# A change to a kernel

A Trainium2 kernel in raw Bass. Each change is traced through the code before it is run; then its result is given, and at the end why.

## The inputs

From the reference program:

~~~python
kernel_name = 'mk_vit_tower_cls_d1_tok_img768_r4_8ad60f'
~~~

The reference program's inputs, by name, type and shape:

~~~text
x: float32 [64, 3, 224, 224]
cls_tok: float32 [1, 1, 192]
L0_tok_W: float32 [192, 768]
L0_tok_b: float32 [192]
L0_attn_W_in: float32 [192, 768]
L0_attn_conv_w: float32 [4, 384, 384]
L0_attn_conv_b: float32 [384]
L0_attn_W_x: float32 [384, 32]
L0_attn_W_dt: float32 [384, 384]
L0_attn_b_dt: float32 [384]
L0_attn_A_log: float32 [384, 16]
L0_attn_D: float32 [384]
L0_attn_W_out: float32 [384, 192]
L0_attn_gamma: float32 [192]
L0_attn_beta: float32 [192]
L0_ffn_switch_w: float32 [192, 8]
L0_ffn_switch_b: float32 [8]
L0_ffn_w1: float32 [8, 192, 768]
L0_ffn_b1: float32 [8, 768]
L0_ffn_w2: float32 [8, 768, 192]
L0_ffn_b2: float32 [8, 192]
~~~

## The kernel

This version passes the check below. Parts that the changes do not touch are left out, as marked.

~~~python
from contextlib import ExitStack
import concourse.bass as bass
from concourse import mybir
F32 = mybir.dt.float32
I32 = mybir.dt.int32
BF16 = mybir.dt.bfloat16
U32 = mybir.dt.uint32
ALU = mybir.AluOpType
ACT = mybir.ActivationFunctionType
AX = mybir.AxisListType
ds = bass.ds
P = 128
IMAGES = 64
PAIRS = IMAGES // 2
PATCHES = 196
L = PATCHES + 1
TOK = IMAGES * L
N2 = 2 * L
H0 = 99
HSTEP = L - H0
DIM = 192
# ... lines 22 to 25 left out
MB = INNER // P
NS = 16
# ... lines 28 to 43 left out
SP = 4
NG = NS // SP
NQ = P // 32
UNITS = MB * NG
# ... lines 48 to 54 stand in the diff
ARENA = 43800
W_HI = FF + FF // 2
W_DOWN = KF * DIM
def need(eng, sem, count):
    if not isinstance(count, int) or count > 0:
        eng.wait_ge(sem, count)
def build(nc, x, cls_tok, tok_w, tok_b, w_inx, w_zlo, w_zhi, conv_w, conv_b, w_x, w_dt, b_dt, a_log, d_skip, w_out, gamma,
          beta, sw_w, sw_b, w_pack, b2, out):
# ... lines 63 to 69 stand in the diff
        def sem(name):
# ... lines 71 to 78 left out
        pick = sb("pick", [P, 2 * NG, P], BF16)
# ... lines 80 to 113 left out
        ob = carve(H0, 4, DIM)
        t_lo = carve(P, 2, L + 3)
        t_hi = carve(P, 2, L + 3)
        xz = [carve(P, 2 * MB, N2) for _ in range(2)]
        spv = carve(P, MB, N2)
# ... lines 119 to 125 stand in the diff
        y = carve(P, MB, N2)
        hb_at = at[0]
        hb = [carve(P, NQ, N2) for _ in range(BUFS)]
# ... lines 129 to 133 left out
        rs1, rs2, rs3 = (carve(H0, 4) for _ in range(3))
        nb1, nb2, nb3 = (carve(H0, 4) for _ in range(3))
# ... lines 136 to 157 left out
        before = carve(H0, H0)
# ... lines 159 to 184 left out
        banks = ctx.enter_context(nc.psum_tensor("banks", [P, 8 * 512], F32))
# ... lines 186 to 207 left out
        s_h = sem("h_ready")
# ... lines 209 to 213 left out
        s_trf_copied = sem("front_transposes_copied")
        s_gmm = sem("front_product_done")
        s_gev = sem("front_product_copied")
        s_x = sem("x_ready")
# ... lines 218 to 222 left out
        s_cb = sem("c_spread")
        s_spa = sem("softplus_abs")
        s_spe = sem("softplus_exp")
        s_spt = sem("softplus_rounded")
        s_spc = sem("softplus_rest")
        s_spl = sem("softplus_ln")
        s_spd = sem("softplus_sum")
# ... lines 230 to 235 left out
        s_cc = sem("c_copied")
        s_pow = [sem(f"deviation_ready{i}") for i in range(3)]
        s_var = [sem(f"variance_ready{i}") for i in range(3)]
        s_ddu = sem("delta_du_stored")
        s_rep = [sem(f"delta_du_spread{m}") for m in range(MB)]
        s_oev = sem("out_product_copied")
        s_dx = sem("skip_product_done")
        s_onorm = sem("out_normalised")
# ... lines 244 to 248 left out
        s_rs2 = sem("rstd2_ready")
# ... lines 250 to 258 left out
        s_trb_copied = sem("back_transposes_copied")
        s_lgmm = sem("logits_product_done")
        s_lg = sem("logits_ready")
# ... lines 262 to 289 left out
        s_put = [sem(f"tile_rows_stored{i}") for i in range(2)]
# ... lines 291 to 299 stand in the diff
            r = g % 2
# ... lines 301 to 305 left out
        def _(sp):
# ... lines 307 to 319 left out
            def load_patches(n):
                need(sp, s_tokmm, 2 * n)
                sp.dma_start(patches[:, :, :, 1:L], x[ds(n, 1)].rearrange("o p k b n -> (o p) k b n")
                             if not isinstance(n, int) else x[n]).then_inc(s_patch, 16)
            def store_rows(n, r):
                sp.wait_ge(s_rows, n + 1)
                t = rows_dram[ds(n * N2, N2), :].rearrange("(b t) d -> t b d", b=2)
                v = rows[r].rearrange("p (b f) d -> p b f d", f=2)
                sp.dma_start(t[0:H0], v[:, :, 0, :]).then_inc(s_stored[r], 16)
                sp.dma_start(t[H0:L], v[1:H0, :, 1, :]).then_inc(s_stored[r], 16)
# ... lines 330 to 367 stand in the diff
            sp.dma_start(slot_id, slot_dram.rearrange("(p c) o -> p (c o)", p=P)).then_inc(s_slot, 16)
            def load_expert(k, g):
# ... lines 370 to 372 left out
                sp.dma_start(wp[g], w_pack[ds(e, 1)].rearrange("o p n -> (o p) n")).then_inc(s_w[g], 16)
                sp.dma_start(b2r[g], b2[ds(e, 1), :].rearrange("o n -> (o n)").partition_broadcast(P)).then_inc(s_w[g], 16)
            sp.wait_ge(s_tex, 1)
# ... lines 376 to 394 left out
        def _(pool):
# ... lines 396 to 401 left out
            def rstd(n, which):
# ... lines 403 to 412 left out
            def times_c(n, r, u):
                pool.wait_ge(s_scan, 2 * (UNITS * n + u + 1))
                pool.wait_ge(s_cc, NG * n + u % NG + 1)
                v = hb[u % BUFS]
# ... lines 417 to 423 stand in the diff
                need(pool, s_stored[r], 16 * (n - r))
                pool.tensor_tensor(rows[r][:, :, 0:DIM], h[r][:, :, :], bet[:, :].unsqueeze(1).to_broadcast([H0, 4, DIM]),
                                   ALU.add).then_inc(s_hbeta, 1)
            def apply_gamma(n):
                pool.wait_ge(s_onorm, n + 1)
                pool.tensor_tensor(ob[:, :, :], ob[:, :, :], gam[:, :].unsqueeze(1).to_broadcast([H0, 4, DIM]),
                                   ALU.mult).then_inc(s_gam, 1)
            def add_residual(n, r):
# ... lines 432 to 494 stand in the diff
            pool.memset(before, 1.0).then_inc(s_pool0, 1)
# ... lines 496 to 559 left out
        def _(act):
# ... lines 561 to 563 left out
            act.activation(neg_a[:, :], neg_a[:, :], ACT.Copy, scale=-1.0).then_inc(s_nega, 1)
            def decays(n, k):
                m, g = k // (2 * NG), k // 2 % NG
                if k % (2 * NG) == 0:
                    act.wait_ge(s_rep[m], REP * (n + 1))
                need(act, s_scan, 2 * UNITS * n + k - 1)
# ... lines 570 to 576 stand in the diff
            def normalise(n, dst, src, rs, nb, s_rs, s_out, cs):
                if cs[0] == 0:
# ... lines 579 to 583 left out
            def front_norm(n, r):
                need(act, s_trf, 2 * n)
                normalise(n, lambda c: hn[:, c, :], lambda c: h[r][:, c, :], rs1, nb1, s_rs1, s_hn, range(4))
            def copy_out(n, o, b):
# ... lines 588 to 597 stand in the diff
                          range(4))
# ... lines 599 to 616 stand in the diff
                        need(act, s_du, n - 1)
                    ins = act.activation(xz[r][:, t, :], src, ACT.Identity, bias=cb[:, t:t + 1])
# ... lines 619 to 634 left out
                ins.then_inc(s_gev, 1)
            def middle_bc(n, r):
# ... lines 637 to 649 stand in the diff
                need(act, s_ddu, DDU * n)
                act.activation(du[:, :, :], spe[:, :, :], ACT.Ln, bias=1.0).then_inc(s_spl, 1)
            def copy_back_t(n, o, b):
# ... lines 653 to 733 stand in the diff
                need(act, s_scat[r], 16 * 8 * ((t - r) // 2) if isinstance(t, int) else 64 * (t - r))
                act.activation(sidx[r], desti[:, ds(t * 8, 8)], ACT.Copy)
                act.activation(sval[r], ids[:, ds(t * 8, 8)], ACT.Copy).then_inc(s_dest[r], 1)
# ... lines 737 to 770 left out
        def _(pe):
# ... lines 772 to 782 left out
            def tok(n, o, b):
# ... lines 784 to 791 left out
            def front_t(n, o, b):
                pe.wait_ge(s_hn, n + 1)
                v = kbank(FT[b], o)
                for f in (1, 0):
                    c = f * HSTEP
# ... lines 797 to 804 stand in the diff
                    pe.matmul(v[:, 0:N2], v_lo[:, k, c], t_lo[:, :, k:k + L], start=(k == 0), stop=False)
# ... lines 806 to 826 stand in the diff
            def spread_b(n, r, u):
                if u == 0:
# ... lines 829 to 837 stand in the diff
                    need(pe, s_yev, MB * n + m)
                    pe.wait_ge(s_x, n + 1)
                    pe.matmul(ps_y[:, 0:N2], skip[:, m, :], xz[r][:, m, :], start=True, stop=False,
                              skip_group_check=True).then_inc(s_dx, 1)
                pe.wait_ge(s_mulp, UNITS * n + u + 1)
                for q in range(NQ):
                    mm = pe.matmul(ps_y[q * 32:(q + 1) * 32, 0:N2], gather_q[:, :], hb[u % BUFS][:, q, :], start=False,
                                   stop=(g == NG - 1), skip_group_check=True)
                mm.then_inc(s_ysum, 1)
# ... lines 847 to 853 stand in the diff
                        mm = pe.matmul(v[0:H0, f * DIM:(f + 1) * DIM], y[:, k, c:c + H0], wout[:, k, :], start=(k == 0),
                                       stop=(k == MB - 1))
# ... lines 856 to 862 stand in the diff
                    mm = pe.transpose(v[0:DLO, (2 + f) * H0:(3 + f) * H0], src[:, P:DIM], ident[0:H0, 0:H0])
                mm.then_inc(s_trb, 1)
            def router(n, o):
                pe.wait_ge(s_trb_copied, 2 * (n + 1))
                for c in range(4):
                    v = kbank(ROUTE, o)[0:H0, c * E:(c + 1) * E]
# ... lines 869 to 1023 stand in the diff
# ... lines 1024 to 1027 left out
            pe.wait_ge(s_lg, PAIRS)
# ... lines 1029 to 1088 left out
        def _(dve):
# ... lines 1090 to 1109 left out
            dve.memset(pick[:, :, :], 0.0).then_inc(s_pick, 1)
# ... lines 1111 to 1118 left out
            for m in range(MB):
                ins = dve.tensor_scalar(skip[:, m, :], ident[:, :], dsk[:, m:m + 1], None, ALU.mult)
            ins.then_inc(s_dve0, 1)
            def embed(n, r, b):
                if b == 0:
                    need(dve, s_hbeta, n - 1)
                dve.wait_ge(s_tokmm, 2 * n + b + 1)
                dve.tensor_tensor(h[r][:, 2 * b:2 * b + 2, :], kbank(TOKS[b], r)[0:H0, 0:2 * DIM].rearrange(
                    "p (f d) -> p f d", f=2), tok_bias[:, :, :], ALU.add).then_inc(s_h, 1)
            def stats(n, src, st, mv, s_in, count, s_rs, s_st, s_mv):
                need(dve, s_rs, n)
# ... lines 1130 to 1138 left out
            def front_stats(n, r):
                stats(n, lambda c: h[r][:, c, :], st1, mv1, s_h, 2 * (n + 1), s_rs1, s_st1, s_mv1)
            def bx(n, u):
                m = u // NG
                if u % NG == 0:
# ... lines 1144 to 1150 stand in the diff
                if k % 2 == 0:
                    dve.wait_ge(s_bx, UNITS * n + k // 2 + 1)
                v = hb[k // 2 % BUFS].rearrange("p q t -> p (q t)")[:, k % 2 * 2 * N2:(k % 2 + 1) * 2 * N2]
                dve.tensor_tensor_scan(v, decay[k % 2], v, 0.0, ALU.mult, ALU.add).then_inc(s_scan, 1)
            def last_bc(n, r):
                v = slice(P - 2 * NS, P)
                dve.wait_ge(s_bcmid, n + 1)
                dve.tensor_tensor(bc3[r][v], bcf[v], bc3[r][v], ALU.subtract).then_inc(s_bc3, 1)
            def take_y(n, r, m):
# ... lines 1160 to 1164 left out
            def out_stats(n):
                stats(n, lambda c: ob[:, c, :], st2, mv2, s_oev, 2 * (n + 1), s_rs2, s_st2, s_mv2)
            def row_stats(n, r):
                stats(n, lambda c: rows[r][:, c, 0:DIM], st3, mv3, s_h2, n + 1, s_rs3, s_st3, s_mv3)
            def take_logits(n, o):
                dve.wait_ge(s_lgmm, n + 1)
                dve.tensor_tensor(logits[:, ds(4 * n, 4), :], kbank(ROUTE, o)[0:H0, 0:4 * E].rearrange(
                    "p (c e) -> p c e", c=4), swb[:, :].unsqueeze(1).to_broadcast([H0, 4, E]), ALU.add).then_inc(s_lg, 1)
            def softplus_t(n):
# ... lines 1174 to 1228 stand in the diff
# ... lines 1229 to 1434 left out
~~~

## The check

Each version is built for the chip and then run in the instruction-level simulator with its race detector on. The run must end, and the outputs must be finite and agree with the reference within bounds. A version can fail by a data race, a semaphore race, a deadlock, NaN or inf, wrong values, a read of memory that it has not written, or a refusal by the build. The simulator fills memory that was never written with NaN and refuses most reads of bytes that still belong to an earlier tile.

## Change 1, to the kernel above

~~~diff
--- before.py
+++ after.py
@@ -48,7 +48,7 @@
 BUFS = 6
 LAG = 3
 REP = 16 * SP
-DDU = 16 * MB * NQ
+DDU = 16 * MB
 PIECES = (0, 2, 3)
 POOL0 = 5
 POOL_SET = 8 + 2 * GRING
@@ -63,7 +63,7 @@
     rows_dram = nc.dram_tensor("rows_scratch", (TOK, 2 * DIM), F32, kind="Internal").ap()
     slot_dram = nc.dram_tensor("slot_scratch", (SLOTS, 1), I32, kind="Internal").ap()
     gate_dram = nc.dram_tensor("gate_scratch", (TOK, 2), F32, kind="Internal").ap()
-    ddu_dram = nc.dram_tensor("delta_du_scratch", (2, MB, 32, 2, NQ, N2), F32, kind="Internal").ap()
+    ddu_dram = nc.dram_tensor("delta_du_scratch", (2, MB, NQ, 32, 2 * N2), F32, kind="Internal").ap()
     with ExitStack() as ctx:
         def sb(name, shape, dt=F32):
             return ctx.enter_context(nc.sbuf_tensor(name, shape, dt))
@@ -119,7 +119,7 @@
         spe = carve(P, MB, N2)
         ddu = carve(P, MB, 2, N2)
         delta, du = ddu[:, :, 0, :], ddu[:, :, 1, :]
-        rep = [carve(P, 2, NQ, N2) for _ in range(MB)]
+        rep = [carve(P, NQ, 2, N2) for _ in range(MB)]
         bcf = carve(P, N2)
         c_rep = [carve(P, NG, N2) for _ in range(2)]
         bc3 = [carve(P, L).bitcast(BF16) for _ in range(2)]
@@ -291,9 +291,11 @@
         CLEAR = 5
         CONSTS = 20
         BC, DT, Z = MB, MB + 1, 2 * MB + 1
-        OUT, BT, ROUTE = 3, 20, 22
-        TOKS, FT, CS = (10, 11), (16, 17), (14, 15, 18, 19)
         K_OF = (0, 1, 2, 5, 6, 7, 8, 9, 12, 13)
+        MADE = (1, 2, 3, 4, 5, 6, 7, 8, 9, 10)
+        TAKEN = (1, 2, 3, 4, 5, 6, 7, 8, 9, 10)
+        OUT, TOKS, FT = (3, 4), (10, 11), (16, 17)
+        BT, CS, ROUTE = (20, 21), (14, 15, 18, 19), 22
         def kbank(k, odd):
             return ps_k2[(k + odd) % 2]
         def hidden_part(g, f):
@@ -330,38 +332,37 @@
             def store_ddu(n, r):
                 sp.wait_ge(s_du, n + 1)
                 for m in range(MB):
-                    for q in range(NQ):
-                        sp.dma_start(ddu_dram[r, m, :, :, q, :], ddu[q * 32:(q + 1) * 32, m]).then_inc(s_ddu, 16)
+                    sp.dma_start(ddu_dram[r, m].rearrange("q c x -> (q c) x"),
+                                 ddu[:, m].rearrange("p c t -> p (c t)")).then_inc(s_ddu, 16)
                 sp.wait_ge(s_ddu, DDU * (n + 1))
                 sp.wait_ge(s_clsrow, 16)
             def load_rep(n, r, m):
                 need(sp, s_scan, 2 * UNITS * (n - 1) + 2 * NG * (m + 1))
                 for j in range(SP):
-                    sp.dma_start(rep[m][j * 32:(j + 1) * 32], ddu_dram[r, m]).then_inc(s_rep[m], 16)
-            def body(i, r, front, tok):
-                if tok:
+                    sp.dma_start(rep[m][j * 32:(j + 1) * 32].rearrange("p q c t -> p q (c t)"),
+                                 ddu_dram[r, m].rearrange("q c x -> c q x")).then_inc(s_rep[m], 16)
+            def body(i, r, on):
+                o = 1 - r
+                if 2 in on:
                     load_patches(i + 2)
-                load_rep(i, r, 2)
-                if front:
-                    store_ddu(i + 1, 1 - r)
-                    load_rep(i + 1, 1 - r, 0)
-                    load_rep(i + 1, 1 - r, 1)
-                if not isinstance(i, int) or i >= 1:
-                    store_rows(i - 1, 1 - r)
+                if 0 in on:
+                    load_rep(i, r, 2)
+                if 1 in on:
+                    store_ddu(i + 1, o)
+                if 1 in on:
+                    load_rep(i + 1, o, 0)
+                if 1 in on:
+                    load_rep(i + 1, o, 1)
+                if -1 in on:
+                    store_rows(i - 1, o)
             sp.wait_ge(s_dve0, 1)
-            load_patches(0)
-            load_patches(1)
-            store_ddu(0, 0)
-            load_rep(0, 0, 0)
-            load_rep(0, 0, 1)
-            for i in range(4):
-                body(i, i % 2, True, True)
+            for i in range(-2, 4):
+                body(i, i % 2, range(-i, PAIRS - i))
             with sp.Fori(4, PAIRS - 3, 2) as i:
-                body(i, 0, True, True)
-                body(i + 1, 1, True, True)
-            body(PAIRS - 2, 0, True, False)
-            body(PAIRS - 1, 1, False, False)
-            store_rows(PAIRS - 1, 1)
+                body(i, 0, range(-4, 4))
+                body(i + 1, 1, range(-4, 4))
+            for i in range(PAIRS - 2, PAIRS + 2):
+                body(i, i % 2, range(-i, PAIRS - i))
             for b in range(2):
                 sp.wait_ge(s_scat[b], 16 * COLS // 2)
             sp.wait_ge(s_fill, 16)
@@ -417,7 +418,7 @@
                 pool.tensor_tensor(v[:, :, :], v[:, :, :], c_rep[r][:, u % NG].unsqueeze(1).to_broadcast([P, NQ, N2]),
                                    ALU.mult).then_inc(s_mulp, 1)
             def rest_bc(n, r):
-                pool.wait_ge(s_gev, 10 * n + BC + 1)
+                pool.wait_ge(s_gev, 10 * n + TAKEN[BC])
                 pool.tensor_tensor(bcf, bcf, bc3[r], ALU.subtract).then_inc(s_bcrest, 1)
             def fill_rows(n, r):
                 pool.wait_ge(s_h, 2 * (n + 1))
@@ -432,63 +433,58 @@
                 pool.wait_ge(s_gam, n + 1)
                 pool.wait_ge(s_hbeta, n + 1)
                 pool.tensor_tensor(rows[r][:, :, 0:DIM], rows[r][:, :, 0:DIM], ob[:, :, :], ALU.add).then_inc(s_h2, 1)
-            def softplus_rest(n):
+            def softplus_sum(n):
                 pool.wait_ge(s_spe, n + 1)
                 pool.tensor_tensor(spv[:, :, :], spv[:, :, :], spe[:, :, :], ALU.add).then_inc(s_spd, 1)
+            def softplus_rest(n):
                 pool.wait_ge(s_spd, n + 1)
                 pool.wait_ge(s_spt, n + 1)
                 pool.tensor_tensor(spv[:, :, :], spv[:, :, :], delta[:, :, :], ALU.subtract).then_inc(s_spc, 1)
-            def make_delta(n, r):
+            def make_delta(n):
                 pool.wait_ge(s_spl, n + 1)
                 pool.wait_ge(s_spc, n + 1)
                 pool.tensor_tensor(delta[:, :, :], spv[:, :, :], du[:, :, :], ALU.add).then_inc(s_delta, 1)
+            def make_du(n, r):
+                pool.wait_ge(s_x, n + 1)
                 pool.wait_ge(s_delta, n + 1)
                 pool.tensor_tensor(du[:, :, :], delta[:, :, :], xz[r][:, 0:MB, :], ALU.mult).then_inc(s_du, 1)
-            def body(i, r, front, tokens):
-                back = not isinstance(i, int) or i >= 1
+            def body(i, r, on):
                 o = 1 - r
-                n = i + 1
                 for u in range(UNITS):
-                    if back and u == 5:
+                    if -1 in on and u == 5:
                         rstd(i - 1, 2)
-                    if front and u == 7:
-                        softplus_rest(n)
-                    if tokens and u == 9:
+                    if 1 in on and u == 7:
+                        softplus_sum(i + 1)
+                    if 1 in on and u == 7:
+                        softplus_rest(i + 1)
+                    if 2 in on and u == 9:
                         rstd(i + 2, 1)
-                    if u:
+                    if 0 in on and u > 0:
                         times_c(i, r, u - 1)
-                    elif back:
+                    if -1 in on and u == 0:
                         times_c(i - 1, o, UNITS - 1)
-                    if u == 2:
+                    if 0 in on and u == 2:
                         fill_rows(i, r)
-                    if front and u == 5:
-                        rest_bc(n, o)
-                    if front and u == 7:
-                        make_delta(n, o)
-                    if back and u == 8:
+                    if 1 in on and u == 5:
+                        rest_bc(i + 1, o)
+                    if 1 in on and u == 7:
+                        make_delta(i + 1)
+                    if 1 in on and u == 7:
+                        make_du(i + 1, o)
+                    if -1 in on and u == 8:
                         apply_gamma(i - 1)
+                    if -1 in on and u == 8:
                         add_residual(i - 1, o)
-                    if back and u == 10:
+                    if -1 in on and u == 10:
                         rstd(i - 1, 3)
             pool.wait_ge(s_pool0, POOL0)
-            rstd(0, 1)
-            rstd(1, 1)
-            rest_bc(0, 0)
-            softplus_rest(0)
-            make_delta(0, 0)
-            for i in range(4):
-                body(i, i % 2, True, True)
+            for i in range(-2, 4):
+                body(i, i % 2, range(-i, PAIRS - i))
             with pool.Fori(4, PAIRS - 3, 2) as i:
-                body(i, 0, True, True)
-                body(i + 1, 1, True, True)
-            body(PAIRS - 2, 0, True, False)
-            body(PAIRS - 1, 1, False, False)
-            n = PAIRS - 1
-            times_c(n, 1, UNITS - 1)
-            rstd(n, 2)
-            apply_gamma(n)
-            add_residual(n, 1)
-            rstd(n, 3)
+                body(i, 0, range(-4, 4))
+                body(i + 1, 1, range(-4, 4))
+            for i in range(PAIRS - 2, PAIRS + 2):
+                body(i, i % 2, range(-i, PAIRS - i))
             pool.wait_ge(s_stored[0], 16 * PAIRS)
             pool.wait_ge(s_stored[1], 16 * PAIRS)
             pool.wait_ge(s_lg, PAIRS)
@@ -570,7 +566,7 @@
                 for f in range(2):
                     q = k % 2 * 2 + f
                     c = (m * NG + g) * NQ + q
-                    d = rep[m][:, 0, q, :].rearrange("p (b t) -> p b t", b=2)[:, :, 1:L]
+                    d = rep[m][:, q, 0, :].rearrange("p (b t) -> p b t", b=2)[:, :, 1:L]
                     o = decay[k % 2][:, f * N2:(f + 1) * N2].rearrange("p (b t) -> p b t", b=2)[:, :, 1:L]
                     ins = act.activation(o, d, ACT.Exp, scale=neg_a[:, c:c + 1])
                 ins.then_inc(s_a, 1)
@@ -588,10 +584,10 @@
                 act.wait_ge(s_opmm, 2 * n + b + 1)
                 if b == 0:
                     need(act, s_h2, n)
-                act.activation(ob[:, 2 * b:2 * b + 2, :].rearrange("p f d -> p (f d)"), kbank(OUT + b, o)[0:H0, 0:2 * DIM],
+                act.activation(ob[:, 2 * b:2 * b + 2, :].rearrange("p f d -> p (f d)"), kbank(OUT[b], o)[0:H0, 0:2 * DIM],
                                ACT.Copy).then_inc(s_oev, 1)
-            def out_norm(n, cs):
-                normalise(n, lambda c: ob[:, c, :], lambda c: ob[:, c, :], rs2, nb2, s_rs2, s_onorm, cs)
+            def out_norm(n):
+                normalise(n, lambda c: ob[:, c, :], lambda c: ob[:, c, :], rs2, nb2, s_rs2, s_onorm, range(4))
             def row_norm(n, r):
                 need(act, s_trb, 2 * (n - 1))
                 normalise(n, lambda c: rows[r][:, c, DIM:2 * DIM], lambda c: rows[r][:, c, 0:DIM], rs3, nb3, s_rs3, s_rows,
@@ -599,18 +595,18 @@
             def copy_front_t(n, o, b):
                 act.wait_ge(s_trf, 2 * n + b + 1)
                 if b == 0:
-                    need(act, s_gmm, 10 * n)
+                    need(act, s_gmm, 10 * (n - 1) + max(*MADE[0:MB], *MADE[Z:]))
                 v = kbank(FT[b], o)
                 act.activation(t_lo[:, b, 1:L + 1], v[:, 0:L], ACT.Copy)
                 act.activation(t_hi[0:DLO, b, 1:L + 1], v[0:DLO, L:2 * L], ACT.Copy)
                 act.activation(t_hi[DLO:P, b, 0:L], v[0:DLO, L:2 * L], ACT.Copy).then_inc(s_trf_copied, 1)
-            def copy_c(n, r, g):
+            def copy_c(n, r, o, g):
                 act.wait_ge(s_cb, NG * n + g + 1)
                 need(act, s_mulp, UNITS * (n - 1))
-                act.activation(c_rep[r][:, g], kbank(CS[g], 1 - r)[:, 0:N2], ACT.Copy).then_inc(s_cc, 1)
-            def copy_product(n, r, t):
-                act.wait_ge(s_gmm, 10 * n + t + 1)
-                src = kbank(K_OF[t], 1 - r)[:, 0:N2]
+                act.activation(c_rep[r][:, g], kbank(CS[g], o)[:, 0:N2], ACT.Copy).then_inc(s_cc, 1)
+            def copy_product(n, r, o, t):
+                act.wait_ge(s_gmm, 10 * n + MADE[t])
+                src = kbank(K_OF[t], o)[:, 0:N2]
                 if t < BC:
                     if t == 0:
                         need(act, s_dx, MB * (n - 1))
@@ -637,13 +633,13 @@
                 act.wait_ge(s_bcrest, n + 1)
                 act.activation(bc3[r][DLO:P], bcf[DLO:P], ACT.Copy).then_inc(s_bcmid, 1)
             def silu_x(n, r):
-                act.wait_ge(s_gev, 10 * n + BC)
+                act.wait_ge(s_gev, 10 * n + max(TAKEN[0:MB]))
                 act.activation(xz[r][:, 0:MB, :], xz[r][:, 0:MB, :], ACT.Silu).then_inc(s_x, 1)
             def silu_z(n, r):
-                act.wait_ge(s_gev, 10 * (n + 1))
+                act.wait_ge(s_gev, 10 * n + max(TAKEN[Z:]))
                 act.activation(xz[r][:, MB:2 * MB, :], xz[r][:, MB:2 * MB, :], ACT.Silu).then_inc(s_z, 1)
             def softplus_exp(n):
-                act.wait_ge(s_gev, 10 * n + Z)
+                act.wait_ge(s_gev, 10 * n + max(TAKEN[DT:Z]))
                 act.activation(spe[:, :, :], spe[:, :, :], ACT.Exp, scale=-1.0).then_inc(s_spe, 1)
             def softplus_ln(n):
                 act.wait_ge(s_spe, n + 1)
@@ -653,81 +649,78 @@
                 act.wait_ge(s_trb, 2 * n + b + 1)
                 if b == 0:
                     need(act, s_lgmm, n)
-                v = kbank(BT + b, o)
+                v = kbank(BT[b], o)
                 act.activation(h2_lo[:, 2 * b:2 * b + 2, :], v[:, 0:2 * H0], ACT.Copy)
                 act.activation(h2_hi[0:DLO, 2 * b:2 * b + 2, :], v[0:DLO, 2 * H0:4 * H0], ACT.Copy).then_inc(s_trb_copied, 1)
-            def body(i, r, front, tokens):
-                back = not isinstance(i, int) or i >= 1
+            def body(i, r, on):
                 o = 1 - r
-                n = i + 1
                 for k in range(2 * UNITS):
-                    decays(i, k)
-                    if front:
-                        for t in {3: (0,), 5: (1,), 7: (2,), 10: (BC,), 11: (DT,), 12: (DT + 1,), 13: (DT + 2,),
-                                  14: (Z,), 17: (Z + 1,), 18: (Z + 2,)}.get(k, ()):
-                            copy_product(n, o, t)
-                        if k == 7:
-                            silu_x(n, o)
-                    if k == 7:
+                    if 0 in on:
+                        decays(i, k)
+                    if 1 in on and k == 3:
+                        copy_product(i + 1, o, r, 0)
+                    if 1 in on and k == 5:
+                        copy_product(i + 1, o, r, 1)
+                    if 1 in on and k == 7:
+                        copy_product(i + 1, o, r, 2)
+                    if 1 in on and k == 7:
+                        silu_x(i + 1, o)
+                    if 0 in on and k == 7:
                         silu_z(i, r)
-                    if back and k in (8, 9):
-                        copy_out(i - 1, r, k - 8)
-                    if front and k == 12:
-                        middle_bc(n, o)
-                    if front and k == 14:
-                        softplus_exp(n)
-                    if front and k == 15:
-                        softplus_ln(n)
-                    if back and k == 16:
-                        out_norm(i - 1, range(4))
-                    if tokens and k == 19:
+                    if -1 in on and k == 8:
+                        copy_out(i - 1, r, 0)
+                    if -1 in on and k == 9:
+                        copy_out(i - 1, r, 1)
+                    if 1 in on and k == 10:
+                        copy_product(i + 1, o, r, BC)
+                    if 1 in on and k == 11:
+                        copy_product(i + 1, o, r, DT)
+                    if 1 in on and k == 12:
+                        copy_product(i + 1, o, r, DT + 1)
+                    if 1 in on and k == 12:
+                        middle_bc(i + 1, o)
+                    if 1 in on and k == 13:
+                        copy_product(i + 1, o, r, DT + 2)
+                    if 1 in on and k == 14:
+                        copy_product(i + 1, o, r, Z)
+                    if 1 in on and k == 14:
+                        softplus_exp(i + 1)
+                    if 1 in on and k == 15:
+                        softplus_ln(i + 1)
+                    if -1 in on and k == 16:
+                        out_norm(i - 1)
+                    if 1 in on and k == 17:
+                        copy_product(i + 1, o, r, Z + 1)
+                    if 1 in on and k == 18:
+                        copy_product(i + 1, o, r, Z + 2)
+                    if 2 in on and k == 19:
                         front_norm(i + 2, r)
-                    if front and k == 20:
-                        copy_c(n, o, 0)
-                        copy_c(n, o, 1)
-                    if tokens and k == 21:
+                    if 1 in on and k == 20:
+                        copy_c(i + 1, o, r, 0)
+                    if 1 in on and k == 20:
+                        copy_c(i + 1, o, r, 1)
+                    if 2 in on and k == 21:
                         copy_front_t(i + 2, r, 0)
+                    if 2 in on and k == 21:
                         copy_front_t(i + 2, r, 1)
-                    if back and k == 22:
+                    if -1 in on and k == 22:
                         row_norm(i - 1, o)
-                    if front and k == 23:
-                        copy_c(n, o, 2)
-                        copy_c(n, o, 3)
-                    if back and k == 23:
+                    if 1 in on and k == 23:
+                        copy_c(i + 1, o, r, 2)
+                    if 1 in on and k == 23:
+                        copy_c(i + 1, o, r, 3)
+                    if -1 in on and k == 23:
                         copy_back_t(i - 1, r, 0)
+                    if -1 in on and k == 23:
                         copy_back_t(i - 1, r, 1)
             act.wait_ge(s_dve0, CLEAR)
-            front_norm(0, 0)
-            copy_front_t(0, 0, 0)
-            copy_front_t(0, 0, 1)
-            for t in range(10):
-                if t == BC:
-                    silu_x(0, 0)
-                copy_product(0, 0, t)
-                if t == BC:
-                    middle_bc(0, 0)
-                if t == Z - 1:
-                    softplus_exp(0)
-                    softplus_ln(0)
-            for g in range(NG):
-                copy_c(0, 0, g)
-            front_norm(1, 1)
-            copy_front_t(1, 1, 0)
-            copy_front_t(1, 1, 1)
-            for i in range(4):
-                body(i, i % 2, True, True)
+            for i in range(-2, 4):
+                body(i, i % 2, range(-i, PAIRS - i))
             with act.Fori(4, PAIRS - 3, 2) as i:
-                body(i, 0, True, True)
-                body(i + 1, 1, True, True)
-            body(PAIRS - 2, 0, True, False)
-            body(PAIRS - 1, 1, False, False)
-            n = PAIRS - 1
-            copy_out(n, 0, 0)
-            copy_out(n, 0, 1)
-            out_norm(n, range(4))
-            row_norm(n, 1)
-            copy_back_t(n, 0, 0)
-            copy_back_t(n, 0, 1)
+                body(i, 0, range(-4, 4))
+                body(i + 1, 1, range(-4, 4))
+            for i in range(PAIRS - 2, PAIRS + 2):
+                body(i, i % 2, range(-i, PAIRS - i))
             act.wait_ge(s_exin, 1)
             act.activation(ex, ex, ACT.Exp).then_inc(s_exout, 1)
             def batch(t, r):
@@ -797,8 +790,8 @@
                     pe.transpose(v[:, c:c + H0], hn[:, 2 * b + f, 0:P], ident[0:H0, 0:H0])
                     mm = pe.transpose(v[0:DLO, L + c:L + c + H0], hn[:, 2 * b + f, P:DIM], ident[0:H0, 0:H0])
                 mm.then_inc(s_trf, 1)
-            def conv(n, r, t):
-                v = kbank(K_OF[t], 1 - r)
+            def conv(n, r, o, t):
+                v = kbank(K_OF[t], o)
                 c = slice(t * P, (t + 1) * P)
                 pe.wait_ge(s_trf_copied, 2 * (n + 1))
                 for k in range(TAPS):
@@ -806,21 +799,23 @@
                 for k in range(2):
                     mm = pe.matmul(v[:, 0:N2], v_hi[:, k, c], t_hi[:, :, 2 * k:2 * k + L], start=False, stop=(k == 1))
                 mm.then_inc(s_gmm, 1)
-            def bc(n, r):
-                v = kbank(K_OF[BC], 1 - r)
+            def bc(n, r, o):
+                v = kbank(K_OF[BC], o)
                 pe.wait_ge(s_x, n + 1)
                 for k in range(MB):
                     mm = pe.matmul(v[:, 0:N2], wx[:, k].rearrange("p c n -> p (c n)"), xz[r][:, k, :], start=(k == 0),
                                    stop=(k == MB - 1))
                 mm.then_inc(s_gmm, 1)
-            def dt(n, r, t):
-                v = kbank(K_OF[t], 1 - r)
+            def dt(n, r, o, t):
+                v = kbank(K_OF[t], o)
+                pe.wait_ge(s_x, n + 1)
                 c = slice((t - DT) * P, (t - DT + 1) * P)
                 for k in range(MB):
                     mm = pe.matmul(v[:, 0:N2], wdt[:, k, c], xz[r][:, k, :], start=(k == 0), stop=(k == MB - 1))
                 mm.then_inc(s_gmm, 1)
-            def z(n, r, t):
-                v = kbank(K_OF[t], 1 - r)
+            def z(n, r, o, t):
+                v = kbank(K_OF[t], o)
+                pe.wait_ge(s_trf_copied, 2 * (n + 1))
                 c = slice((t - Z) * P, (t - Z + 1) * P)
                 pe.matmul(v[:, 0:N2], wz_lo[:, c], t_lo[:, :, 1:L + 1], start=True, stop=False)
                 pe.matmul(v[:, 0:N2], wz_hi[:, c], t_hi[:, :, 1:L + 1], start=False, stop=True).then_inc(s_gmm, 1)
@@ -829,9 +824,9 @@
                     pe.wait_ge(s_bc3, n + 1)
                 need(pe, s_bx, UNITS * n + u)
                 pe.matmul(ps_b[:, 0:N2], pick[:, u % NG, :], bc3[r], start=True, stop=True).then_inc(s_bb, 1)
-            def spread_c(n, r, g):
+            def spread_c(n, r, o, g):
                 pe.wait_ge(s_bc3, n + 1)
-                pe.matmul(kbank(CS[g], 1 - r)[:, 0:N2], pick[:, NG + g, :], bc3[r], start=True, stop=True).then_inc(s_cb, 1)
+                pe.matmul(kbank(CS[g], o)[:, 0:N2], pick[:, NG + g, :], bc3[r], start=True, stop=True).then_inc(s_cb, 1)
             def state_sum(n, r, u):
                 m, g = u // NG, u % NG
                 if g == 0:
@@ -847,7 +842,7 @@
             def out_product(n, o, b):
                 if b == 0:
                     pe.wait_ge(s_yev, MB * (n + 1))
-                v = kbank(OUT + b, o)
+                v = kbank(OUT[b], o)
                 for f in range(2):
                     c = b * L + f * HSTEP
                     for k in range(MB):
@@ -856,7 +851,7 @@
                 mm.then_inc(s_opmm, 1)
             def back_t(n, r, o, b):
                 pe.wait_ge(s_rows, n + 1)
-                v = kbank(BT + b, o)
+                v = kbank(BT[b], o)
                 for f in range(2):
                     src = rows[r][:, 2 * b + f, DIM:2 * DIM]
                     pe.transpose(v[:, f * H0:(f + 1) * H0], src[:, 0:P], ident[0:H0, 0:H0])
@@ -869,155 +864,145 @@
                     pe.matmul(v, h2_lo[:, c, :], sww_lo[:, :], start=True, stop=False)
                     mm = pe.matmul(v, h2_hi[:, c, :], sww_hi[:, :], start=False, stop=True)
                 mm.then_inc(s_lgmm, 1)
-            def body(i, r, front, tokens):
-                back = not isinstance(i, int) or i >= 1
+            def body(i, r, on):
                 o = 1 - r
-                n = i + 1
                 for u in range(UNITS):
-                    if u + 1 < UNITS:
+                    if 0 in on and u + 1 < UNITS:
                         spread_b(i, r, u + 1)
-                    elif front:
-                        spread_b(n, o, 0)
-                    if u >= LAG:
+                    if 1 in on and u + 1 == UNITS:
+                        spread_b(i + 1, o, 0)
+                    if 0 in on and u >= LAG:
                         state_sum(i, r, u - LAG)
-                    elif back:
+                    if -1 in on and u < LAG:
                         state_sum(i - 1, o, UNITS + u - LAG)
-                    if front and u == 0:
-                        need(pe, s_cc, NG * (i + 1))
-                        need(pe, s_trb_copied, 2 * (i - 1))
-                        conv(n, o, 0)
-                    if front and u == 1:
-                        need(pe, s_lg, i - 1)
-                        conv(n, o, 1)
-                    if front and u == 2:
-                        pe.wait_ge(s_gev, 10 * n + 1)
-                        conv(n, o, 2)
-                    if back and u == 3:
-                        if front:
-                            pe.wait_ge(s_gev, 10 * n + 2)
+                    if 1 in on and u == 0:
+                        if -2 in on:
+                            pe.wait_ge(s_trb_copied, 2 * (i - 2) + 2)
+                        elif 0 in on:
+                            pe.wait_ge(s_cc, NG * i + 4)
                         else:
-                            pe.wait_ge(s_cc, NG * n)
-                            pe.wait_ge(s_lg, i - 1)
+                            pe.wait_ge(s_trf_copied, 2 * (i + 1) + 2)
+                        conv(i + 1, o, r, 0)
+                    if 1 in on and u == 1:
+                        if -2 in on:
+                            pe.wait_ge(s_lg, i - 2 + 1)
+                        elif 0 in on:
+                            pe.wait_ge(s_cc, NG * i + 3)
+                        else:
+                            pe.wait_ge(s_trf_copied, 2 * (i + 1) + 1)
+                        conv(i + 1, o, r, 1)
+                    if 1 in on and u == 2:
+                        pe.wait_ge(s_gev, 10 * (i + 1) + 1)
+                        conv(i + 1, o, r, 2)
+                    if -1 in on and u == 3:
+                        if 1 in on:
+                            pe.wait_ge(s_gev, 10 * (i + 1) + 2)
+                        else:
+                            pe.wait_ge(s_lg, i - 2 + 1)
                         out_product(i - 1, r, 0)
-                        if front:
-                            pe.wait_ge(s_gev, 10 * n + 3)
+                    if -1 in on and u == 3:
+                        if 1 in on:
+                            pe.wait_ge(s_gev, 10 * (i + 1) + 3)
+                        else:
+                            pe.wait_ge(s_trb_copied, 2 * (i - 2) + 2)
                         out_product(i - 1, r, 1)
-                    if front and u == 4:
-                        need(pe, s_oev, 2 * i - 1)
-                        bc(n, o)
-                        need(pe, s_oev, 2 * i)
-                        dt(n, o, DT)
-                    if front and u == 5:
-                        pe.wait_ge(s_gev, 10 * n + BC + 1)
-                        dt(n, o, DT + 1)
-                        pe.wait_ge(s_gev, 10 * n + DT + 1)
-                        dt(n, o, DT + 2)
-                    if front and u == 6:
-                        pe.wait_ge(s_gev, 10 * n + DT + 2)
-                        z(n, o, Z)
-                    if tokens and u == 6:
-                        pe.wait_ge(s_gev, 10 * n + DT + 3)
+                    if 1 in on and u == 4:
+                        if -1 in on:
+                            pe.wait_ge(s_oev, 2 * (i - 1) + 1)
+                        else:
+                            pe.wait_ge(s_gev, 10 * (i + 1) + 2)
+                        bc(i + 1, o, r)
+                    if 1 in on and u == 4:
+                        if -1 in on:
+                            pe.wait_ge(s_oev, 2 * (i - 1) + 2)
+                        else:
+                            pe.wait_ge(s_gev, 10 * (i + 1) + 3)
+                        dt(i + 1, o, r, DT)
+                    if 1 in on and u == 5:
+                        pe.wait_ge(s_gev, 10 * (i + 1) + 4)
+                        dt(i + 1, o, r, DT + 1)
+                    if 1 in on and u == 5:
+                        pe.wait_ge(s_gev, 10 * (i + 1) + 5)
+                        dt(i + 1, o, r, DT + 2)
+                    if 1 in on and u == 6:
+                        pe.wait_ge(s_gev, 10 * (i + 1) + 6)
+                        z(i + 1, o, r, Z)
+                    if 2 in on and u == 6:
+                        if 1 in on:
+                            pe.wait_ge(s_gev, 10 * (i + 1) + 7)
                         tok(i + 2, r, 0)
-                    if tokens and u == 7:
-                        pe.wait_ge(s_gev, 10 * n + Z + 1)
+                    if 2 in on and u == 7:
+                        if 1 in on:
+                            pe.wait_ge(s_gev, 10 * (i + 1) + 8)
                         tok(i + 2, r, 1)
-                    if front and u == 8:
-                        if tokens:
+                    if 1 in on and u == 8:
+                        if 2 in on:
                             pe.wait_ge(s_h, 2 * (i + 2) + 1)
                         else:
-                            pe.wait_ge(s_gev, 10 * n + DT + 3)
-                        z(n, o, Z + 1)
-                        if tokens:
-                            pe.wait_ge(s_h, 2 * (i + 3))
+                            pe.wait_ge(s_gev, 10 * (i + 1) + 7)
+                        z(i + 1, o, r, Z + 1)
+                    if 1 in on and u == 8:
+                        if 2 in on:
+                            pe.wait_ge(s_h, 2 * (i + 2) + 2)
                         else:
-                            pe.wait_ge(s_gev, 10 * n + Z + 1)
-                        z(n, o, Z + 2)
-                    if front and u == 9:
-                        pe.wait_ge(s_gev, 10 * n + Z + 2)
-                        spread_c(n, o, 0)
-                        pe.wait_ge(s_gev, 10 * n + Z + 3)
-                        spread_c(n, o, 1)
-                    if tokens and u == 10:
-                        pe.wait_ge(s_cc, NG * n + 1)
+                            pe.wait_ge(s_gev, 10 * (i + 1) + 8)
+                        z(i + 1, o, r, Z + 2)
+                    if 1 in on and u == 9:
+                        pe.wait_ge(s_gev, 10 * (i + 1) + 9)
+                        spread_c(i + 1, o, r, 0)
+                    if 1 in on and u == 9:
+                        pe.wait_ge(s_gev, 10 * (i + 1) + 10)
+                        spread_c(i + 1, o, r, 1)
+                    if 2 in on and u == 10:
+                        if 1 in on:
+                            pe.wait_ge(s_cc, NG * (i + 1) + 1)
+                        else:
+                            pe.wait_ge(s_h, 2 * (i + 2) + 1)
                         front_t(i + 2, r, 0)
-                        pe.wait_ge(s_cc, NG * n + 2)
+                    if 2 in on and u == 10:
+                        if 1 in on:
+                            pe.wait_ge(s_cc, NG * (i + 1) + 2)
+                        else:
+                            pe.wait_ge(s_h, 2 * (i + 2) + 2)
                         front_t(i + 2, r, 1)
-                    if front and u == 11:
-                        if tokens:
+                    if 1 in on and u == 11:
+                        if 2 in on:
                             pe.wait_ge(s_trf_copied, 2 * (i + 2) + 1)
                         else:
-                            pe.wait_ge(s_cc, NG * n + 1)
-                        spread_c(n, o, 2)
-                        if tokens:
-                            pe.wait_ge(s_trf_copied, 2 * (i + 3))
+                            pe.wait_ge(s_cc, NG * (i + 1) + 1)
+                        spread_c(i + 1, o, r, 2)
+                    if 1 in on and u == 11:
+                        if 2 in on:
+                            pe.wait_ge(s_trf_copied, 2 * (i + 2) + 2)
                         else:
-                            pe.wait_ge(s_cc, NG * n + 2)
-                        spread_c(n, o, 3)
-                    if back and u == 11:
-                        if front:
-                            pe.wait_ge(s_cc, NG * n + 3)
+                            pe.wait_ge(s_cc, NG * (i + 1) + 2)
+                        spread_c(i + 1, o, r, 3)
+                    if -1 in on and u == 11:
+                        if 1 in on:
+                            pe.wait_ge(s_cc, NG * (i + 1) + 3)
                         else:
-                            pe.wait_ge(s_oev, 2 * i)
+                            pe.wait_ge(s_oev, 2 * (i - 1) + 2)
                         back_t(i - 1, o, r, 0)
-                        if front:
-                            pe.wait_ge(s_cc, NG * n + 4)
+                    if -1 in on and u == 11:
+                        if 1 in on:
+                            pe.wait_ge(s_cc, NG * (i + 1) + 4)
+                        else:
+                            pe.wait_ge(s_oev, 2 * (i - 1) + 1)
                         back_t(i - 1, o, r, 1)
+                    if -1 in on and u == 11:
+                        pe.wait_ge(s_trb_copied, 2 * (i - 1) + 1)
                         router(i - 1, r)
             pe.wait_ge(s_const, 16 * CONSTS)
             pe.wait_ge(s_pool0, POOL0)
             pe.wait_ge(s_dve0, CLEAR)
             pe.wait_ge(s_vcopy, VPROD)
-            tok(0, 0, 0)
-            tok(0, 0, 1)
-            pe.wait_ge(s_h, 2)
-            tok(1, 1, 0)
-            tok(1, 1, 1)
-            pe.wait_ge(s_h, 4)
-            front_t(0, 0, 0)
-            front_t(0, 0, 1)
-            conv(0, 0, 0)
-            conv(0, 0, 1)
-            pe.wait_ge(s_gev, 1)
-            conv(0, 0, 2)
-            bc(0, 0)
-            dt(0, 0, DT)
-            pe.wait_ge(s_gev, BC + 1)
-            dt(0, 0, DT + 1)
-            pe.wait_ge(s_gev, DT + 1)
-            dt(0, 0, DT + 2)
-            pe.wait_ge(s_gev, DT + 2)
-            z(0, 0, Z)
-            pe.wait_ge(s_gev, Z + 1)
-            z(0, 0, Z + 1)
-            z(0, 0, Z + 2)
-            pe.wait_ge(s_gev, Z + 2)
-            spread_c(0, 0, 0)
-            pe.wait_ge(s_gev, Z + 3)
-            spread_c(0, 0, 1)
-            pe.wait_ge(s_cc, 2)
-            spread_c(0, 0, 2)
-            spread_c(0, 0, 3)
-            pe.wait_ge(s_cc, 4)
-            front_t(1, 1, 0)
-            front_t(1, 1, 1)
-            spread_b(0, 0, 0)
-            for i in range(4):
-                body(i, i % 2, True, True)
+            for i in range(-2, 4):
+                body(i, i % 2, range(-i, PAIRS - i))
             with pe.Fori(4, PAIRS - 3, 2) as i:
-                body(i, 0, True, True)
-                body(i + 1, 1, True, True)
-            body(PAIRS - 2, 0, True, False)
-            body(PAIRS - 1, 1, False, False)
-            n = PAIRS - 1
-            for u in range(UNITS - LAG, UNITS):
-                state_sum(n, 1, u)
-            pe.wait_ge(s_lg, n)
-            out_product(n, 0, 0)
-            out_product(n, 0, 1)
-            pe.wait_ge(s_oev, 2 * PAIRS)
-            back_t(n, 1, 0, 0)
-            back_t(n, 1, 0, 1)
-            router(n, 0)
+                body(i, 0, range(-4, 4))
+                body(i + 1, 1, range(-4, 4))
+            for i in range(PAIRS - 2, PAIRS + 2):
+                body(i, i % 2, range(-i, PAIRS - i))
             def rank(src):
                 for half in range(2):
                     v = src.rearrange("p e c -> p (e c)")[:, half * 512:(half + 1) * 512]
@@ -1144,7 +1129,7 @@
                     dve.wait_ge(s_rep[m], REP * (n + 1))
                 dve.wait_ge(s_bb, UNITS * n + u + 1)
                 need(dve, s_ysum, UNITS * n + u - BUFS + 1)
-                dve.tensor_tensor(hb[u % BUFS][:, :, :], rep[m][:, 1],
+                dve.tensor_tensor(hb[u % BUFS][:, :, :], rep[m][:, :, 1, :],
                                   ps_b[:, 0:N2].unsqueeze(1).to_broadcast([P, NQ, N2]), ALU.mult).then_inc(s_bx, 1)
             def scan(n, k):
                 dve.wait_ge(s_a, 2 * UNITS * n + k + 1)
@@ -1174,55 +1159,42 @@
                 dve.wait_ge(s_spe, n + 1)
                 need(dve, s_ddu, DDU * n)
                 dve.tensor_scalar(delta[:, :, :], spe[:, :, :], 1.0, -1.0, ALU.add, ALU.add).then_inc(s_spt, 1)
-            def body(i, r, front, tokens):
-                back = not isinstance(i, int) or i >= 1
+            def body(i, r, on):
                 o = 1 - r
                 for k in range(2 * UNITS):
-                    if k % 2 == 0:
-                        bx(i, k // 2)
-                    scan(i, k)
-                    if k == 0 and (not isinstance(i, int) or i >= 2):
-                        take_logits(i - 2, o)
-                    if back:
-                        if k == 5:
-                            take_y(i - 1, o, 2)
-                        if k == 9:
-                            out_stats(i - 1)
-                        if k == 19:
-                            row_stats(i - 1, o)
-                    if k in (13, 21):
-                        take_y(i, r, (k - 13) // 8)
-                    if front:
-                        if k == 13:
-                            last_bc(i + 1, o)
-                        if k == 14:
-                            softplus_t(i + 1)
-                    if tokens:
-                        if k in (15, 16):
-                            embed(i + 2, r, k - 15)
-                        if k == 17:
-                            front_stats(i + 2, r)
-            embed(0, 0, 0)
-            embed(0, 0, 1)
-            front_stats(0, 0)
-            embed(1, 1, 0)
-            embed(1, 1, 1)
-            front_stats(1, 1)
-            last_bc(0, 0)
-            softplus_t(0)
-            for i in range(4):
-                body(i, i % 2, True, True)
+                    if 0 in on:
+                        if k % 2 == 0:
+                            bx(i, k // 2)
+                        scan(i, k)
+                    if -2 in on and k == 0:
+                        take_logits(i - 2, r)
+                    if -1 in on and k == 5:
+                        take_y(i - 1, o, 2)
+                    if -1 in on and k == 9:
+                        out_stats(i - 1)
+                    if 0 in on and k == 13:
+                        take_y(i, r, 0)
+                    if 1 in on and k == 13:
+                        last_bc(i + 1, o)
+                    if 1 in on and k == 14:
+                        softplus_t(i + 1)
+                    if 2 in on and k == 15:
+                        embed(i + 2, r, 0)
+                    if 2 in on and k == 16:
+                        embed(i + 2, r, 1)
+                    if 2 in on and k == 17:
+                        front_stats(i + 2, r)
+                    if -1 in on and k == 19:
+                        row_stats(i - 1, o)
+                    if 0 in on and k == 21:
+                        take_y(i, r, 1)
+            for i in range(-2, 4):
+                body(i, i % 2, range(-i, PAIRS - i))
             with dve.Fori(4, PAIRS - 3, 2) as i:
-                body(i, 0, True, True)
-                body(i + 1, 1, True, True)
-            body(PAIRS - 2, 0, True, False)
-            body(PAIRS - 1, 1, False, False)
-            n = PAIRS - 1
-            take_logits(n - 1, 1)
-            take_y(n, 1, 2)
-            out_stats(n)
-            row_stats(n, 1)
-            take_logits(n, 0)
+                body(i, 0, range(-4, 4))
+                body(i + 1, 1, range(-4, 4))
+            for i in range(PAIRS - 2, PAIRS + 2):
+                body(i, i % 2, range(-i, PAIRS - i))
             steps = [0]
             def link(ins):
                 steps[0] += 1
~~~

### Trace

1. Hunks, in order.
- `DDU` becomes 16·MB; `ddu_dram` becomes (2, MB, NQ, 32, 2·N2); `rep[m]` becomes [P, NQ, 2, N2].
- `MADE`, `TAKEN` are new; `OUT`, `BT` become tuples with the old values.
- SP: one store per m, a rearranged `load_rep`, `body(i, r, on)` replaces the prologue.
- Pool: `softplus_rest` and `make_delta` are split; `make_du` waits on `s_x`.
- ACT: `rep` index swapped, `copy_c`/`copy_product` take `o`, waits rewritten through `MADE`/`TAKEN`.
- PE: `o` arguments, added waits, bank waits rewritten per stage.
- DVE: `rep[m][:, :, 1, :]`; `take_logits(i - 2, r)` replaces `take_logits(i - 2, o)`.
- All engines: loops over i = -2..3, the `Fori`, and 30..33.

2. Constants. `Z = 2*MB+1` and ten entries in `K_OF` give MB = 3; NG = 4, NQ = 4, UNITS = 12, BC = 3, DT = 4, Z = 7. `s_ddu` gains 3·16 = 48 per pair, equal to the new `DDU`. The new waits evaluate to: `rest_bc` 10n+4, `silu_x` 10n+3, `silu_z` 10n+10, `softplus_exp` 10n+7, `copy_front_t` 10(n-1)+10, `copy_product` 10n+t+1. Each equals the old value.

3. Layout. The store puts partition q·32+c in DRAM row (q, c), with x = (c2, t) of 788 elements. `ddu[:, m]` is contiguous per partition, and dim 0 stays the partition. The load gives partition j·32+c the data [q, (c2, t)] of row (q, c). So `rep[m][:, q, 0, :]` is delta of channel q·32+c and `rep[m][:, :, 1, :]` is du with shape [P, NQ, N2], as before. All partition stepping is on the DRAM side. `s_rep[m]` gains 4·16 = `REP`. The size of `rep` is unchanged. Layout agrees.

4. Stage sets. i=-2: on = range(2, 34), only stage 2. i=-1: stages 1, 2. i=30: range(-30, 2), stages -2..1. i=31: -2..0. i=32: -2, -1. i=33: -2. The `Fori` covers i = 4..29. `-1 % 2` = 1 in Python, so pair n always has buffer n % 2.

5. Bank of the router result. `kbank(k, odd)` is `ps_k2[(k + odd) % 2]`. PE runs `router(i - 1, r)`, so pair n is written in trip n+1 with o = (n+1) % 2, bank `(22 + n + 1) % 2`. For pair 0: trip 1, r = 1, bank `ps_k2[1]`. The passing DVE code ran `take_logits(i - 2, o)` in trip n+2 with o = 1 - n % 2 = (n+1) % 2, the same bank; its tail `router(31, 0)` and `take_logits(31, 0)` agree too. The new line passes `r`: trip 2, r = 0, `kbank(22, 0)` = `ps_k2[0]`. Does the writer move with it? `ROUTE` is still 22 and `router(i - 1, r)` keeps `r`. The reader now takes the other bank on every pair.

6. What `ps_k2[0]` holds at that read. In trip 1 (r = 1), u = 11: `back_t(0, 0, 1, 0)` uses `kbank(20, 1)` = `ps_k2[1]`; `back_t(0, 0, 1, 1)` uses `kbank(21, 1)` = `ps_k2[0]`. `router` waits `s_trb_copied >= 2`, so ACT's copy of that bank is complete, and `take_logits` waits `s_lgmm >= 1`. The bytes `[0:H0, 0:4*E]` are therefore written, finite transposed rows of image b = 1, not logits. Written earlier, so no NaN from this read; the values are wrong for certain.

7. Is that read ordered against the next writer of `ps_k2[0]`? In trip 2 (r = 0), u = 0: `conv(3, 1, 0, 0)` writes `kbank(K_OF[0], 0)` = `ps_k2[0]`, columns `0:N2`, all partitions. The waits before it: `s_trb_copied >= 2*(2-2)+2 = 2`, and inside `conv`, `s_trf_copied >= 8`. The wait on DVE's read, `s_lg >= i - 2 + 1 = 1`, stands only before `conv(..., 1)` at u = 1, which guards `ps_k2[1]`. Other waits ahead of `conv` 0 in trip 2: `spread_b(2, 0, 1)` needs `s_bx >= 25`, raised by `bx(2, 0)`, and `state_sum(1, 1, 9)` needs `s_yev`/`s_mulp` counts. DVE's order at k = 0 is `bx(2, 0)`, `scan(2, 0)`, `take_logits(0, 0)`. `s_bx = 25` comes from an instruction before the read, so it says nothing of the read. `s_mulp >= 22` follows `s_scan >= 44`, reached in trip 1. No wait places the matmul after the read.

8. The opposite order. `take_logits(0)` waits `s_lgmm >= 1` only, raised in trip 1; `scan(2, 0)` waits `s_a >= 49`, whose `decays(2, 0)` precedes `copy_product(3, ..., 0)` on ACT. Nothing places the read after `conv` either, and had it done so the data would still be foreign. A TensorE write and a VectorE read of the same bytes are unordered. The Trainium skill, "PSUM — Partial Sum Buffer", states that two engines on one bank and quadrant at once raise a collision and that guarding goes by bank. ACT's `copy_product(3, 1, 0, 0)` reads the same bank afterwards, also unordered with DVE's read. The pattern repeats each trip through i = 30, with parity alternating.

9. Start-up trips. i=-2: `load_patches(0)`, `tok(0, 0, b)` to banks 0, 1; `embed` reads the same; `front_t(0, 0, b)` waits `s_h` 1, 2 and `s_hn`; `copy_front_t` uses `need` with -10+10 = 0, skipped. i=-1 (r = 1): `conv(0, 0, 1, 0)` goes to bank 1 after `s_trf_copied >= 2`; `copy_product(0, 0, 1, 0)` reads `kbank(0, 1)`, matching. The sequence alternates: K 2 waits `s_gev` 1, K 5 (bank 0) waits 2, K 6 (bank 1) waits 3, `tok(1, 1, 0)` K 10 (bank 1) waits 7, the copy of K 8. ACT order `silu_x` (k=7), BC copy (k=10), `middle_bc` (k=12) matches Pool's `rest_bc` and DVE's `last_bc`. `spread_b(0, 0, 0)` now precedes `spread_c` 2, 3 and waits only `s_bc3`. No cycle appears. The waits inside `tok` and `rstd` are left out.

10. Trips 0 and 1. `conv(1, ..., 0)` at r = 0 writes bank 0; the last user was K 19 in trip -1, `(19+1) % 2` = 0, copied at `s_cc = 4`, and the wait is 4. `conv` 1 waits 3 for K 18. Trip 1 has -1 but not -2, and waits `s_cc >= 8`; the previous trip had no back stage. Closed by those lines.

11. Tail. i=31 (r = 1): `out_product(30, 1, 0)` writes `(3+1) % 2` = 0, the bank of router 29 (trip 30, r = 0), after `s_lg >= 30`. `out_product(30, 1, 1)` writes bank 1 after `s_trb_copied >= 60`, while DVE now reads bank 1 in `take_logits(29, 1)`; PE has already waited `s_lg >= 30`, so that one is ordered, with wrong data. Final counts reach `s_lg = 32`; SP stores rows 31 at i = 32.

12. Weighing. Counts, layout and start-up waits close on the printed lines. The fault is `take_logits(i - 2, r)`: it reads the bank opposite to the router's. Wrong logits are certain but are compared only at the end; the unordered pair of `conv` 0's write and DVE's read arises already in trip 2 and lacks an ordering on every schedule. The race detector should report a PSUM race there first; wrong values are the second candidate.

Verdict before the run: it fails with a data race (chance of passing: 3 in 100).

### Result

The version failed with a data race.

~~~text
PsumBankConflict: PSUM bank conflict (core 0): DVE READ(banks) and the earlier PE WRITE(banks) both use PSUM bank 6, partitions 0-31, and nothing orders them: the earlier instruction is PE instruction #426 and engine DVE is only synchronized with PE instructions through #415.
Prior Instruction I-3940 :  PE Matmult out=[dt.float32@banks_set+3072:[[4096, 128], [1, 394]]] in=[dt.float32@arena_set+5838:[[43800, 128], [200, 2], [1, 197]], dt.float32@v_hi_set+384:[[768, 128], [1, 128]]] start_tensor_calc=False stop_tensor_calc=True tile_size=(128, 128) tile_position=(0, 0)  update:S[front_product_done]++1
Current Instruction I-6446 : DVE TensorTensor wait:S[logits_product_done]>=1 out=[dt.float32@logits_set:[[1024, 99], [1, 32]]] in=[dt.float32@banks_set+3072:[[4096, 99], [1, 32]], dt.float32@swb_set:[[8, 99], [0, 4], [1, 8]]] op=AluOpType.add  update:S[logits_ready]++1
~~~

## Trying a fix

Step 5 found this fault and steps 7 and 8 its missing order. The message's DVE read, waiting `logits_product_done >= 1`, is `take_logits(0, 0)` in trip 2; PE instruction #426, the `v_hi` matmul raising `front_product_done`, closes `conv(3, 1, 0, 0)`. Bank 6 is `ps_k2[0]`; the router wrote `ps_k2[1]`.

~~~diff
--- before.py
+++ after.py
@@ -1168,5 +1168,5 @@
                         scan(i, k)
                     if -2 in on and k == 0:
-                        take_logits(i - 2, r)
+                        take_logits(i - 2, o)
                     if -1 in on and k == 5:
                         take_y(i - 1, o, 2)
~~~

With `o`, the reader in trip n+2 takes the bank that `router` wrote in trip n+1, and `s_lg` stands before the next PE write there: `conv` 1 at u = 1, or `out_product` in trip 31. Trips 32 and 33 write no such bank. No count or space changes. The remaining risk is a second fault in the rewritten start-up or tail waits, whose helpers are partly left out; steps 9 to 11 found none. Chance of passing: 84 in 100.

The patched version passed the check.

The run confirms that restoring `o` is enough for the check; the patched version was not run on a chip. The patch cures the fault: the read and `router` select one bank again, with no wait added. It gives up no overlap, and of the change only that argument. One remark is false: "Trips 32 and 33 write no such bank". In trip 32 `out_product(31, 0, 0)` writes `ps_k2[1]`, which `take_logits(30, 1)` reads, after `s_lg >= 31`.

## Why change 1 failed

The rule is in the Trainium skill, "PSUM — Partial Sum Buffer": two engines on one bank and quadrant must be ordered. Before the change, `take_logits(i - 2, o)` read the router's bank, and `need(pe, s_lg, i - 1)` before `conv(n, o, 1)` held back its next writer.

A chip would be harmed (not run): the logits come from the wrong bank on any schedule, and the skill states that such an overlap raises a collision error.

The trace in hindsight. Two side remarks are false, and neither touches the verdict. Step 8 calls ACT's `copy_product(3, 1, 0, 0)` unordered with DVE's read, but it follows `decays(2, 3)`, which waits `s_scan >= 50`, raised by `scan(2, 1)`, and DVE issues that scan after `take_logits(0, 0)`. Step 7 gives `state_sum(1, 1, 9)` a wait on `s_yev`, but that wait stands under `g == 0` and here g = 1. Steps 5 and 7 decided the outcome. The message settles the ranking of step 12: the conflict came before any comparison of values. The wrong logits of step 6 vanish in the patched version through the same line. Step 2 inferred MB = 3 from `K_OF`; step 9 set aside the left-out waits in `tok` and `rstd`, and the patched version passed with them unchanged.

To carry over. When a pipelined loop is rewritten and PSUM banks alternate by trip parity, work out for one pair the bank that the writer's call and the reader's call each select, counting the trips between them. Then check that the next write to that same bank is ordered after the read, by a wait on the reader's semaphore or through other waits that follow the read.
